# A change to a kernel

A Trainium2 kernel in raw Bass. Each change is traced through the code before it is run; then its result is given, and at the end why.

## The inputs

From the reference program:

~~~python
kernel_name = 'mk_recurrent_d2_jaxref_r8_8caf19'
~~~

The reference program's inputs, by name, type and shape:

~~~text
L0_attn_x: float32 [16, 256, 128]
L0_attn_W_w: float32 [384, 128]
L0_attn_W_b: float32 [384]
L0_attn_proj_w: float32 [128, 128]
L0_attn_proj_b: float32 [128]
L0_attn_ln_g: float32 [128]
L0_attn_ln_b: float32 [128]
L0_attn_rpb: float32 [511, 16]
L0_ffn_gate_W: float32 [128, 8]
L0_ffn_gate_b: float32 [8]
L0_ffn_W1: float32 [8, 128, 512]
L0_ffn_b1: float32 [8, 512]
L0_ffn_W2: float32 [8, 512, 128]
L0_ffn_b2: float32 [8, 128]
L1_attn_W_Q: float32 [128, 128]
L1_attn_W_K: float32 [128, 128]
L1_attn_W_V: float32 [128, 128]
L1_ffn_Wr: float32 [128, 8]
L1_ffn_rb: float32 [8]
L1_ffn_W1: float32 [8, 128, 256]
L1_ffn_W2: float32 [8, 256, 128]
L1_ffn_W3: float32 [8, 128, 256]
L1_ffn_Ws1: float32 [128, 256]
L1_ffn_Ws2: float32 [256, 128]
L1_ffn_Ws3: float32 [128, 256]
~~~

## The kernel

This version passes the check below. Parts that the changes do not touch are left out, as marked.

~~~python
from contextlib import ExitStack
import numpy as np
import concourse.bass as bass
from concourse import mybir
F32 = mybir.dt.float32
BF16 = mybir.dt.bfloat16
I32 = mybir.dt.int32
ALU = mybir.AluOpType
ACT = mybir.ActivationFunctionType
X = mybir.AxisListType.X
P = 128
B, S = 16, 256
NT = B * S // P
GT = 4
NG = NT // GT
H, HD = 16, 8
E = 8
F0 = 512
F1 = 256
SLOTS = 256
SHARED = B * S // SLOTS
ROUTED0 = (B * S + E * (SLOTS - 1)) // SLOTS
ROUTED1 = (2 * B * S + E * (SLOTS - 1)) // SLOTS
AHEAD = (4, 8)
# ... lines 25 to 36 left out
QUAD = 4
# ... lines 38 to 42 left out
FILLS0 = -(-ROUTED0 * SLOTS // (P * FILLED))
FILLS1 = ROUTED1 * SLOTS // (P * FILLED)
HALF = H // 2
SCALE0 = float(1.0 / np.sqrt(np.float32(P)))
SCALE1 = 1.0 / float(np.sqrt(P))
class Sems:
# ... lines 49 to 55 left out
    def clear(self, sp, cleared):
        for one in self.all:
            sp.sem_clear(one)
        sp.drain().then_inc(cleared, 1)
    def again(self):
        left = iter(self.all)
        return lambda: next(left)
def ids_of(R, tiles):
    return R.xn[:, tiles[0]:tiles[-1] + 1, P:P + 1].bitcast(I32)
def wait_if(eng, sem, value):
    if not isinstance(value, int) or value > 0:
        eng.wait_ge(sem, value)
# ... lines 68 to 79 stand in the diff
    per_tile = [P, NT, E]
    own = range(SHARED0)
    p_y = p_x
    def group(g):
        return slice(GT * g, GT * (g + 1))
    def sync(sp):
        for g in range(NG):
            r = g % loaded
# ... lines 88 to 90 left out
        for name in ("x_ok", "xn_ok", "prod_ok", "turned"):
            sp.wait_ge(s[name], 1)
        sp.wait_ge(s["tables_in"], 48)
        before_it.clear(sp, s["cleared"])
# ... lines 95 to 98 left out
    def turn(pe, g):
        wait_if(pe, s["xt_ok"], g - 1)
        pe.wait_ge(s["xn_ok"], GT * (g + 1))
        for k in range(GT):
            mm = pe.transpose(p_x[g % 2][:, k * P:(k + 1) * P], R.xn[:, GT * g + k, 0:P], R.ident[:])
        mm.then_inc(s["turned"], 1)
    def router(pe, g):
        pe.wait_ge(s["xt_ok"], g + 1)
        for t in range(GT * g, GT * (g + 1)):
            mm = pe.matmul(p_g[:, E * t:E * (t + 1)], R.xt[:, P * t:P * (t + 1)], R.gate_w[1][:],
                           start=True, stop=True)
        mm.then_inc(s["gated"], 1)
# ... lines 111 to 118 stand in the diff
            pe.wait_ge(s["tables_in"], 48)
            pe.wait_ge(s["cleared"], 1)
        wait_if(pe, s["read_ok"], 2 * (i - 1))
        for c in range(4):
            mm = pe.matmul(ph[u][c // 2][:, c % 2 * SLOTS:(c % 2 + 1) * SLOTS], f.w_sh[:, c * P:(c + 1) * P],
                           R.xt[:, SLOTS * i:SLOTS * (i + 1)], start=True, stop=True)
        mm.then_inc(s["up_ok"], 1)
    def down(pe, i):
# ... lines 127 to 129 left out
        for k in range(2):
            for c in range(2):
                at = c * SLOTS + k * P
                mm = pe.matmul(p_y[u][:, k * P:(k + 1) * P], hid[u][:, at:at + P],
                               f.w_sh[:, (4 + c) * P:(5 + c) * P], start=(c == 0), stop=(c == 1))
        mm.then_inc(s["down_ok"], 1)
    def tensor(pe):
        for g in range(NG):
            turn(pe, g)
            if g:
                router(pe, g - 1)
        router(pe, NG - 1)
        up(pe, 0)
# ... lines 143 to 149 stand in the diff
        r = g % loaded
        act.wait_ge(y_in[r], 16 * (g // loaded + 1))
        act.activation(y[r][:], y[r][:], ACT.Silu).then_inc(s["gate_ok"], 1)
    def normalise(act, g):
        act.wait_ge(s["shift_ok"], g + 1)
        for t in range(GT * g, GT * (g + 1)):
            act.activation(R.xn[:, t, 0:P], R.x[:, t, :], ACT.Identity, bias=shift[:, t:t + 1],
                           scale=R.rstd[:, t:t + 1]).then_inc(s["xn_ok"], 1)
# ... lines 158 to 163 stand in the diff
        wait_if(act, s["hid_ok"], i - 1)
        act.activation(pre[u][:], ph[u][1][:], ACT.Silu).then_inc(s["read_ok"], 1)
        act.activation(lin[u][:], ph[u][0][:], ACT.Copy).then_inc(s["read_ok"], 1)
    def read_y(act, i):
        act.wait_ge(s["down_ok"], i + 1)
        act.activation(f.shared[:, 2 * i:2 * i + 2, :], p_y[i % 2][:, 0:2 * P].rearrange("p (k d) -> p k d", k=2),
                       ACT.Copy).then_inc(s["y_ok"], 1)
    def scalar(act):
        for g in range(3):
            gate(act, g)
        for g in range(NG):
            normalise(act, g)
            if g + 3 < NG:
                gate(act, g + 3)
            if g:
# ... lines 179 to 184 stand in the diff
            read_y(act, i)
    def multiply(pool, g):
        r = g % loaded
        pool.wait_ge(s["gate_ok"], g + 1)
        pool.tensor_tensor(y[r][:], y[r][:], R.s[:, group(g), :], ALU.mult).then_inc(s["prod_ok"], 1)
    def inverse_std(pool, g):
        pool.wait_ge(s["mv_ok"], GT * (g + 1))
        pool.tensor_tensor(R.var_eps[:, group(g)], R.mean_var[:, group(g), 1], R.eps[:].to_broadcast([P, GT]),
                           ALU.add).then_inc(s["eps_ok"], 1)
        pool.wait_ge(s["eps_ok"], g + 1)
        pool.tensor_tensor(R.rstd[:, group(g)], R.var_eps[:, group(g)], R.neg_half[:].to_broadcast([P, GT]),
                           ALU.pow).then_inc(s["rstd_ok"], 1)
    def gpsimd(pool):
        multiply(pool, 0)
        for g in range(NG):
            if g + 1 < NG:
                multiply(pool, g + 1)
            inverse_std(pool, g)
        for i in own:
# ... lines 204 to 206 left out
            pool.tensor_tensor(hid[u][:], lin[u][:], pre[u][:], ALU.mult).then_inc(s["hid_ok"], 1)
    def vector(dve):
        done = [0]
        def step(ins):
            done[0] += 1
            ins.then_inc(s["steps"], 1)
            dve.wait_ge(s["steps"], done[0])
        def add(g):
            dve.wait_ge(s["prod_ok"], g + 1)
            dve.tensor_tensor(R.x[:, group(g), :], R.x[:, group(g), :], y[g % loaded][:], ALU.add
# ... lines 217 to 223 left out
        def shift_x(g):
            dve.wait_ge(s["rstd_ok"], g + 1)
            dve.scalar_tensor_tensor(out=shift[:, group(g)], in0=R.mean_var[:, group(g), 0], scalar=-1.0,
                                     in1=R.rstd[:, group(g)], op0=ALU.mult, op1=ALU.mult
                                     ).then_inc(s["shift_ok"], 1)
        for g in range(NG):
            add(g)
# ... lines 231 to 268 stand in the diff
            step(dve.tensor_reduce(pos_f[:], hit[:], X, ALU.add))
# ... lines 270 to 279 stand in the diff
        pool.indirect_dma_start(D["slots0"], bass.IndirectOffsetOnAxis(ap=R.pos[0][:, t:t + 1], axis=0),
                                R.xn[:, t, :], None).then_inc(R.scattered, 16)
def first_half(nc, R, D, f):
    tag = "a0_"
    quads, args, banks = H // QUAD, 3, 3
    last = B * quads
    subtracted = EXP_FIRST
    e_tiles, e_ahead, C = ROUTED0, AHEAD[0], F0 // P
    b_up = (4 + C) * P
    with ExitStack() as ctx:
# ... lines 290 to 323 left out
        hit, mask_bf = sb("hit", [P, NT, E]), sb("mask_bf", [P, E, NT], BF16)
        count, upto, slot = sb("count", [P, E, NT]), sb("upto", [P, E, NT]), sb("slot", [P, E, NT])
        over = sb("over", [P, E, B * S // SLOTS])
        total, tiles, ends, start = (sb(name, [P, E]) for name in ("total", "tiles", "ends", "start"))
        before, owner = sb("before", [P, ROUTED0, E]), sb("owner", [P, ROUTED0])
        var_eps, rstd = sb("var_eps", [P, 2]), sb("rstd", [P, 2])
        p_qk, p_misc, p_o = ps("p_qk"), ps("p_misc"), ps("p_o")
        p_s = [ps(f"p_s{r}") for r in range(banks)]
        p_t = [ps(f"p_t{r}") for r in range(2)]
        m = Middle()
        over_prob = prob_more[:].rearrange("p x c -> p (x c)")
        over_va = [va[u][:].rearrange("p a b c d e -> p (a b c d e)") for u in range(2)]
        m.y = [low[1][:], low[2][:]] + [over_prob[:, 2 * S * n:2 * S * (n + 1)].rearrange("p (t d) -> p t d", d=P)
# ... lines 337 to 348 stand in the diff
        at_x = AHEAD[1] * WCOLS1
        m.x_in = [over_stack[:, at_x + 2 * XROW * r:at_x + 2 * XROW * (r + 1)].rearrange("p (t c) -> p t c", t=2)
                  for r in range(AHEAD[1] - 1)]
        m.x_in.append(over_fill[1][:, 2 * S:2 * S + 2 * XROW].rearrange("p (t c) -> p t c", t=2))
        m.y_out = [e_ws[:, 2 * P * r:2 * P * (r + 1)].rearrange("p (t d) -> p t d", t=2) for r in range(AHEAD[1])]
# ... lines 354 to 359 stand in the diff
        m.along, m.across = (low[n][:].rearrange("p a s -> p (a s)") for n in (1, 2))
        m.qk = [over_prob[:, 2 * S * u:2 * S * (u + 1)] for u in range(2)]
        m.prob_t = [over_prob[:, 2 * S * (2 + u):2 * S * (3 + u)].rearrange("p (t k) -> p t k", t=2) for u in range(2)]
        m.top = [one.rearrange("p (n t d) -> p n t d", n=2, t=GT) for one in
                 (high[1][:].rearrange("p a s -> p (a s)"), high[2][:].rearrange("p a s -> p (a s)"), over_va[0], over_va[1])]
        m.neg_max, m.total1, m.rden = sb("neg_max", [P, 2]), sb("total1", [P, 2]), [sb(f"h_rden{u}", [P, 2]) for u in range(2)]
# ... lines 366 to 372 stand in the diff
            "xn_ok", "x_turned", "xt_ok", "gated", "w_ok", "bv_wide_ok", "bv_projected", "b_proj_ok", "residual_ok",
            "route", "mask_ok", "ranked", "counted", "routed", "owned", "fill_zero",
            "e_turned", "e_ids_ok", "e_x_ok", "e_up_ok", "e_pre_ok", "e_hid_ok", "e_down_ok", "e_y_ok", "fill_ok", "neg_ok", "biased",
            "zeros_ok", "ones_ok", "qk_mm", "part1", "part2", "part3", "rest_ok", "v_mm", "v_ok", "scored", "max_ok",
            "low_ok", "exp_ok", "turned", "prob_ok", "weighed", "o_raw_ok", "o_turned", "rden_ok", "on_ok", "on_turned",
            "o_t_ok", "projected", "y_ok", "stats_ok", "mv_ok", "eps_ok", "rstd_ok", "yg_ok", "s_ok")}
        fill_sent = sem.pair(tag + "fill_sent")
        e_w_in = [sem(f"{tag}e_w_in{r}") for r in range(e_ahead)]
        e_x_ready = [sem(f"{tag}e_x_ready{r}") for r in range(XRING)]
        x_in = [sem(f"{tag}x_in{g}") for g in range(NG)]
# ... lines 383 to 385 left out
        y = p_misc[:, S:2 * S].rearrange("p (t d) -> p t d", t=2)
# ... lines 387 to 414 left out
        def e_load_w(sp, i):
            r = i % e_ahead
            e = sp.value_load(R.tile_expert[0:1, i:i + 1], min_val=0, max_val=E - 1)
# ... lines 418 to 420 left out
            sp.dma_start(e_b_down[r][:], D["b2"][bass.ds(e, 1), :].to_broadcast([P, P])).then_inc(e_w_in[r], 16)
        def e_load_x(sp, i):
# ... lines 423 to 427 left out
            sp.dma_start(e_x_in[r][:], D["slots0"][SLOTS * i:SLOTS * (i + 1), :].rearrange("(p t) d -> p t d", p=P)
                         ).then_inc(e_x_ready[r], 16)
        @block.sync
        def _(sp):
# ... lines 432 to 436 left out
            for g in range(2, NG):
# ... lines 438 to 445 left out
            sp.dma_start(R.rb[:], wide("rb", E)).then_inc(s["c_in"], 16)
# ... lines 447 to 452 left out
            sp.wait_ge(s["owned"], 1)
# ... lines 454 to 472 left out
        def turn_x(pe, g):
            wait_if(pe, s["xt_ok"], g - 1)
            for k in range(GT):
                t = GT * g + k
                pe.wait_ge(s["xn_ok"], t + 1)
                mm = pe.transpose(p_s[g % 2][:, k * P:(k + 1) * P], R.xn[:, t, 0:P], R.ident[:])
            mm.then_inc(s["x_turned"], 1)
        def gate(pe, g):
            pe.wait_ge(s["xt_ok"], g + 1)
            if g == 0:
                pe.wait_ge(s["w_in"], 16 * 3)
            for t in range(GT * g, GT * (g + 1)):
                mm = pe.matmul(p_misc[:, E * t:E * (t + 1)], R.xt[:, P * t:P * (t + 1)], R.gate_w[0][:],
                               start=True, stop=True)
            mm.then_inc(s["gated"], 1)
        def rank(pe):
            pe.wait_ge(s["mask_ok"], 1)
            flat = mask_bf[:].rearrange("p e t -> p (e t)")
            pe.matmul(p_misc[:, 0:E * NT], R.upper_bf[:], flat, start=True, stop=True)
            pe.matmul(p_misc[:, E * NT:2 * E * NT], R.ones_bf[:], flat, start=True, stop=True).then_inc(s["ranked"], 1)
        def project_bv(pe):
            pe.wait_ge(s["bv_wide_ok"], 1)
            pe.matmul(p_t[0][:, 0:P], bv_wide[:], R.w_proj[:], start=True, stop=True).then_inc(s["bv_projected"], 1)
        def project(pe, b):
            wait_if(pe, s["part3"], b)
            if b == 0:
                pe.wait_ge(s["xt_ok"], 1)
# ... lines 500 to 502 left out
            pe.matmul(p_qk[:, 0:S], R.w_qkv[:, 0:P], R.xt[:, S * b:S * (b + 1)], start=True, stop=True)
            pe.matmul(p_qk[:, S:2 * S], R.w_qkv[:, P:2 * P], R.xt[:, S * b:S * (b + 1)], start=True, stop=True
                      ).then_inc(s["qk_mm"], 1)
        def values_in(b):
            return p_qk if b else p_o
# ... lines 508 to 515 left out
        def score(pe, m, x):
# ... lines 517 to 522 left out
            pe.matmul(p_s[n % banks][:, 0:S], q[:, P:S], k, start=True, stop=True)
            pe.matmul(p_s[n % banks][:, S:S + P], q[:, 0:P], k[:, 0:P], start=True, stop=True).then_inc(s["scored"], 1)
        def turn(pe, m, x):
# ... lines 526 to 533 left out
            r, bank = m % args, p_t[n % 2]
            pe.transpose(bank[:, 0:P], low[r][:, x, :], R.ident[:])
            pe.transpose(bank[:, P:S], high[r][:, x, 0:P], R.ident[:])
            pe.transpose(bank[:, S:S + P], high[r][:, x, P:S], R.ident[:]).then_inc(s["turned"], 1)
        def weigh(pe, m):
# ... lines 539 to 546 left out
            def early(x, start, stop):
                return pe.matmul(p_o[32 * x:32 * (x + 1), S * i2:S * (i2 + 1)], va[b % 2][:, 0, i1, i2, x, :],
                                 prob[m % 2][x][:, 0:S], start=start, stop=stop)
            def late(x):
                return pe.matmul(p_o[32 * x:32 * (x + 1), S * i2 + P:S * (i2 + 1)], va[b % 2][:, 1, i1, i2, x, :],
# ... lines 552 to 561 left out
        def turn_o(pe, b):
# ... lines 563 to 566 left out
            for q in range(2):
                for i2 in range(2):
                    at = (2 * q + i2) * P
                    mm = pe.transpose(p_misc[:, at:at + P], o_raw[:, i2, q * P:(q + 1) * P], R.ident[:])
            mm.then_inc(s["o_turned"], 1)
        def turn_on(pe, b):
            pe.wait_ge(s["on_ok"], b + 1)
            for q in range(2):
                mm = pe.transpose(p_misc[:, q * P:(q + 1) * P], o_n[:, q, :], R.ident[:])
            mm.then_inc(s["on_turned"], 1)
        def project_o(pe, b):
            pe.wait_ge(s["o_t_ok"], b + 1)
            for q in range(2):
                mm = pe.matmul(p_misc[:, S + q * P:S + (q + 1) * P], o_t[:, q * P:(q + 1) * P], R.w_proj[:],
# ... lines 581 to 591 left out
        def e_up(pe, i):
# ... lines 593 to 601 left out
            for c in range(C):
                mm = pe.matmul(e_ph[u][c // 2][:, c % 2 * SLOTS:(c % 2 + 1) * SLOTS], e_w[r][:, c * P:(c + 1) * P],
# ... lines 604 to 626 left out
        def _(pe):
# ... lines 628 to 632 left out
            for g in range(2, NG):
# ... lines 634 to 637 left out
            pe.wait_ge(s["xt_ok"], NG)
# ... lines 639 to 678 left out
        def e_x_copy(act, i):
            act.wait_ge(s["e_turned"], i + 1)
            wait_if(act, s["e_up_ok"], 2 * (i - 1))
            act.activation(e_x_t[i % 2][:], e_pt[:, 0:SLOTS], ACT.Copy).then_inc(s["e_x_ok"], 1)
# ... lines 683 to 694 left out
        def normalise_x(act, g):
            for t in range(GT * g, GT * (g + 1)):
                act.wait_ge(s["x_shift_ok"], g + 1)
                act.activation(R.xn[:, t, 0:P], R.x[:, t, :], ACT.Identity, bias=x_shift[:, t:t + 1],
                               scale=R.rstd[:, t:t + 1]).then_inc(s["xn_ok"], 1)
        def copy_xt(act, g):
            act.wait_ge(s["x_turned"], g + 1)
            act.activation(R.xt[:, GT * P * g:GT * P * (g + 1)], p_s[g % 2][:], ACT.Copy).then_inc(s["xt_ok"], 1)
# ... lines 703 to 708 left out
        def first_part(act, b):
            act.wait_ge(s["qk_mm"], b + 1)
            wait_if(act, spilled[b % 2], 48 * (b // 2))
            for k in range(2):
                act.activation(part[b % 2][:, 0, k * S:(k + 1) * S], p_qk[:, k * S:(k + 1) * S], ACT.Identity,
                               bias=R.b_qk[:, k:k + 1]).then_inc(s["part1"], 1)
        def second_part(act, b):
            act.wait_ge(s["rest_ok"], 2 * (b + 1))
            act.activation(part[b % 2][:, 1, :], p_qk[:], ACT.Copy).then_inc(s["part2"], 1)
        def read_v(act, b):
# ... lines 719 to 722 left out
            for k in range(2):
# ... lines 724 to 726 left out
                act.activation(own, values_in(b)[:, k * P:(k + 1) * P].rearrange("p (i m d) -> p i m d", i=2, d=HD),
                               ACT.Copy
# ... lines 729 to 735 left out
        def numerator(act, m, x):
            n = QUAD * m + x
            act.wait_ge(s["turned"], n + 1)
            wait_if(act, s["weighed"], m - 1)
            if x == EXP_FIRST:
                act.activation(prob[m % 2][x], p_t[n % 2][:, 0:S + P], ACT.Copy).then_inc(s["prob_ok"], 1)
            else:
                act.activation(prob[m % 2][x], p_t[n % 2][:, 0:S + P], ACT.Exp).then_inc(s["prob_ok"], 1)
        def copy_o(act, b):
            act.wait_ge(s["weighed"], quads * (b + 1))
            wait_if(act, s["o_turned"], b)
            act.activation(o_raw[:].rearrange("p i q -> p (i q)"), p_o[:], ACT.Copy).then_inc(s["o_raw_ok"], 1)
        def copy_ot(act, b):
            act.wait_ge(s["on_turned"], b + 1)
            wait_if(act, s["projected"], b)
            act.activation(o_t[:], p_misc[:, 0:S], ACT.Copy).then_inc(s["o_t_ok"], 1)
# ... lines 752 to 808 left out
        def rest(dve, b, of):
            dve.wait_ge(s["part1"], 2 * (b + 1))
            for k in of:
                cols = slice(k * S, (k + 1) * S)
                dve.scalar_tensor_tensor(out=p_qk[:, cols], in0=p_qk[:, cols], scalar=R.b_qk[:, k:k + 1],
                                         in1=part[b % 2][:, 0, cols], op0=ALU.add, op1=ALU.subtract
                                         ).then_inc(s["rest_ok"], 1)
        def third_part(dve, b):
            dve.wait_ge(s["part2"], b + 1)
            dve.tensor_tensor(part[b % 2][:, 2, :], p_qk[:], part[b % 2][:, 1, :], ALU.subtract
                              ).then_inc(s["part3"], 1)
        def row_max(dve, m, x):
            h, r = QUAD * (m % quads) + x, m % args
            n = QUAD * m + x
            if x == 0:
                wait_if(dve, s["turned"], QUAD * (m - args + 1))
# ... lines 825 to 827 left out
            for t, cols, at, out in ((1, slice(0, S), slice(0, S), high[r]), (0, slice(S, S + P), slice(P, S), low[r])):
                dve.tensor_tensor_reduce(out=out[:, x, :], in0=p_s[n % banks][:, cols], in1=bias_q[:, h, at],
                                         scale=1.0, scalar=-3.0e38, op0=ALU.add, op1=ALU.max,
                                         accum_out=top[r][:, t, x:x + 1]).then_inc(s["max_ok"], 1)
        def normalise(dve, b):
            dve.wait_ge(s["o_turned"], b + 1)
            got = p_misc[:].rearrange("p (n c) -> p n c", c=2 * HD)
            dve.reciprocal(rden[:].unsqueeze(2), got[:, :, HD:HD + 1]).then_inc(s["rden_ok"], 1)
            dve.wait_ge(s["rden_ok"], b + 1)
            wait_if(dve, s["on_turned"], b)
            dve.tensor_tensor(o_n[:].rearrange("p q (n d) -> p (q n) d", d=HD), got[:, :, 0:HD],
                              rden[:].unsqueeze(2).to_broadcast([P, 2 * H, HD]), ALU.mult).then_inc(s["on_ok"], 1)
        def residual(dve, b):
            dve.wait_ge(s["projected"], b + 1)
            dve.wait_ge(s["residual_ok"], b // 2 + 1)
            dve.tensor_tensor(y, y, R.s[:, 2 * b:2 * b + 2, :], ALU.add).then_inc(s["y_ok"], 1)
# ... lines 844 to 852 left out
        def centre(dve, b, k):
            dve.wait_ge(s["mv_ok"], 2 * (b + 1))
            dve.scalar_tensor_tensor(out=y[:, k, :], in0=y[:, k, :], scalar=mean_var[:, k, 0:1], in1=R.ln_g[:],
                                     op0=ALU.subtract, op1=ALU.mult).then_inc(s["yg_ok"], 1)
        def affine(dve, b, k):
            dve.wait_ge(s["yg_ok"], 2 * b + k + 1)
            dve.wait_ge(s["rstd_ok"], b + 1)
            dve.scalar_tensor_tensor(out=R.s[:, 2 * b + k, :], in0=y[:, k, :], scalar=rstd[:, k:k + 1], in1=R.ln_b[:],
                                     op0=ALU.mult, op1=ALU.add).then_inc(s["s_ok"], 1)
# ... lines 862 to 868 left out
        def shift_x(dve, g):
            of = slice(GT * g, GT * (g + 1))
            dve.wait_ge(s["x_rstd_ok"], g + 1)
            dve.scalar_tensor_tensor(out=x_shift[:, of], in0=R.mean_var[:, of, 0], scalar=-1.0, in1=R.rstd[:, of],
                                     op0=ALU.mult, op1=ALU.mult).then_inc(s["x_shift_ok"], 1)
        def scale_w(dve):
            dve.wait_ge(s["w_in"], 16 * 3)
            dve.tensor_scalar(R.w_qkv[:, 0:P], R.w_qkv[:, 0:P], SCALE0, None, ALU.mult).then_inc(s["w_ok"], 1)
            dve.tensor_scalar(R.b_qk[:, 0:1], R.b_qk[:, 0:1], SCALE0, None, ALU.mult).then_inc(s["w_ok"], 1)
        def widen_bv(dve):
            dve.wait_ge(s["c_in"], 16 * 8)
            dve.tensor_copy(bv_wide[:], R.b_v[:].to_broadcast([P, P])).then_inc(s["bv_wide_ok"], 1)
        def add_bv(dve):
            dve.wait_ge(s["bv_projected"], 1)
            dve.tensor_tensor(R.b_proj[:], p_t[0][:, 0:P], R.b_proj[:], ALU.add).then_inc(s["b_proj_ok"], 1)
        per_tile = [P, NT, E]
        em8 = R.expert_m8[:].unsqueeze(1).to_broadcast(per_tile)
        done = [0]
        def step(dve, ins):
            done[0] += 1
            ins.then_inc(s["route"], 1)
            dve.wait_ge(s["route"], done[0])
        def read_logits(dve):
            dve.wait_ge(s["gated"], NG)
            dve.wait_ge(s["c_in"], 16 * 8)
            step(dve, dve.tensor_tensor(R.logits[:], p_misc[:, 0:E * NT].rearrange("p (t e) -> p t e", e=E),
                                        R.gb[:].unsqueeze(1).to_broadcast(per_tile), ALU.add))
# ... lines 896 to 904 left out
        def route_mask(dve):
            dve.tensor_copy(mask_bf[:].rearrange("p e t -> p t e"), R.pick[0][:]).then_inc(s["mask_ok"], 1)
        def route_count(dve):
            dve.wait_ge(s["ranked"], 1)
            dve.tensor_copy(count[:].rearrange("p e t -> p (e t)"), p_misc[:, E * NT:2 * E * NT]).then_inc(s["counted"], 1)
# ... lines 910 to 941 left out
        def route_expert(dve):
            step(dve, dve.tensor_scalar(owner[:], owner[:], float(E - 1), None, ALU.min))
            dve.tensor_copy(R.tile_expert[0:1, 0:ROUTED0], owner[0:1, :]).then_inc(s["owned"], 1)
# ... lines 945 to 984 left out
        def e_bias(dve, i):
            r, u = i % e_ahead, i % 2
            dve.wait_ge(e_w_in[r], 32 * (i // e_ahead + 1))
            for n in range(2):
                dve.wait_ge(s["e_up_ok"], 2 * i + n + 1)
                wait_if(dve, s["e_hid_ok"], 2 * (i - 1))
                dve.tensor_tensor(e_pre[u][:, 2 * n:2 * n + 2, :], e_ph[u][n][:].rearrange("p (c s) -> p c s", c=2),
                                  e_w[r][:, b_up + 2 * n:b_up + 2 * n + 2].unsqueeze(2).to_broadcast([P, 2, SLOTS]),
                                  ALU.add).then_inc(s["e_pre_ok"], 1)
# ... lines 994 to 1063 left out
        def subtract_max(pool, m):
            r = m % args
            pool.wait_ge(s["max_ok"], 2 * (QUAD * m + subtracted))
            for t, arg, w in ((1, high[r], S), (0, low[r], P)):
                pool.tensor_tensor(arg[:, 0:subtracted, :], arg[:, 0:subtracted, :],
                                   top[r][:, t, 0:subtracted].unsqueeze(2).to_broadcast([P, subtracted, w]),
                                   ALU.subtract).then_inc(s["low_ok"], 1)
# ... lines 1071 to 1074 left out
        def rstd_x(pool, g):
            of = slice(GT * g, GT * (g + 1))
# ... lines 1077 to 1085 left out
        def mask_bias(pool, q):
            pool.wait_ge(R.bias_in[q], 16)
            of = bias_q[:, QUAD * q:QUAD * (q + 1), P:S]
            pool.affine_select(out=of, in_=of, compare_op=ALU.is_ge, fill=-BIG, base=0,
                               pattern=[[0, QUAD], [-1, P]], channel_multiplier=1).then_inc(s["biased"], 1)
        def add_b_proj(pool, g):
# ... lines 1092 to 1094 left out
            of = slice(GT * g, GT * (g + 1))
            pool.tensor_tensor(R.s[:, of, :], R.xn[:, of, 0:P], R.b_proj[:].unsqueeze(1).to_broadcast([P, GT, P]),
                               ALU.add).then_inc(s["residual_ok"], 1)
# ... lines 1098 to 1125 left out
        def _(pool):
            pool.memset(R.xn[:, :, P:XROW], 0.0).then_inc(s["flags"], 1)
            pool.memset(R.ident[:], 0.0).then_inc(s["flags"], 1)
            pool.memset(R.ones_bf[:], 1.0).then_inc(s["flags"], 1)
# ... lines 1130 to 1165 left out
            for n in range(last):
# ... lines 1167 to 1179 left out
                at, steps = n - SCATTER0, last - 2 - SCATTER0
# ... lines 1181 to 1195 left out
def second(R, D, f, m, sem, again):
    tiles, ahead, C = ROUTED1, AHEAD[1], F1 // P
    w, x_in, y_out, x_t, hid, pre = m.w, m.x_in, m.y_out, m.x_t, m.hid1, m.pre1
    along, across, qk, v, prob, decayed, prob_t = m.along, m.across, m.qk, m.v, m.prob, m.decayed, m.prob_t
    neg_max, total, rden, top, hit, best, top_logit = m.neg_max, m.total1, m.rden, m.top, m.hit, m.best, m.top_logit
    bank, ms = m.bank, m.s
    pt, ph, py = bank[0], [[bank[1], bank[2]], [bank[3], bank[4]]], [bank[5], bank[6]]
    p_v, p_a, p_b, p_s, p_p, p_o = bank[0], bank[1], bank[2], bank[3:5], bank[5:7], bank[7]
# ... lines 1204 to 1229 left out
    def load_top(sp, g):
        r = g % TOPS
        wait_if(sp, s["mixed"], GT * (g - TOPS + 1))
        for n in range(2):
            of = D["tok1"][n * B * S:(n + 1) * B * S, :].rearrange("(p t) d -> p t d", p=P)
# ... lines 1235 to 1239 left out
    def sync(sp):
        sp.wait_ge(ms["owned"], 1)
# ... lines 1242 to 1252 left out
        for r in range(ahead):
            sp.wait_ge(sent[r], 32 * len(range(r, tiles, ahead)))
# ... lines 1255 to 1263 left out
    def gpsimd(pool):
        def send_in(t, n, done):
            pool.indirect_dma_start(D["slots1"], bass.IndirectOffsetOnAxis(ap=R.pos[n][:, t:t + 1], axis=0),
                                    R.xn[:, t, :], None).then_inc(done, 16)
# ... lines 1268 to 1274 left out
        def decay_it(b):
            pool.wait_ge(s["prob_ok"], 2 * (b + 1))
            wait_if(pool, s["p_turned"], b)
            pool.tensor_tensor(decayed, prob, f.decay, ALU.mult).then_inc(s["decayed_ok"], 1)
        def gated(b):
            g, of = b // 2, slice(2 * b, 2 * b + 2)
# ... lines 1281 to 1285 left out
            pool.tensor_tensor(R.x[:, of, :], R.x[:, of, :], R.s[:, of, :], ALU.add).then_inc(s["pool_x"], 1)
# ... lines 1287 to 1293 left out
        pool.wait_ge(ms["placed"], 1)
# ... lines 1295 to 1298 left out
        pool.wait_ge(ms["placed"], 2)
# ... lines 1300 to 1333 left out
    def turn(pe, i):
# ... lines 1335 to 1341 left out
        mm.then_inc(s["turned"], 1)
# ... lines 1343 to 1366 left out
    def project(pe, b):
# ... lines 1368 to 1371 left out
        if b == FIRST:
            pe.wait_ge(s["hid_ok"], tiles - 1)
# ... lines 1374 to 1378 left out
    def values(pe, b):
        wait_if(pe, s["v_ok"], b)
        if b == FIRST:
            pe.wait_ge(s["x_ok"], tiles)
# ... lines 1383 to 1387 left out
    def score(pe, b):
# ... lines 1389 to 1391 left out
        if b == FIRST:
            pe.wait_ge(s["hid_ok"], tiles)
# ... lines 1394 to 1397 left out
    def turn_p(pe, b):
# ... lines 1399 to 1403 left out
        if b == FIRST:
            pe.wait_ge(s["y_ok"], tiles)
# ... lines 1406 to 1455 left out
    def sh_gate(act, i):
# ... lines 1457 to 1459 left out
        act.activation(pre[u].rearrange("p c s -> p (c s)"), ph[u][1][:], ACT.Silu).then_inc(s["sh_pre"], 1)
    def x_copy(act, i):
        act.wait_ge(s["turned"], i + 1)
        wait_if(act, s["up_ok"], i - 1)
        act.activation(x_t[i % 2], pt[:, 0:SLOTS], ACT.Copy).then_inc(s["x_ok"], 1)
    def gate_it(act, i):
# ... lines 1466 to 1468 left out
        act.activation(pre[u].rearrange("p c s -> p (c s)"), ph[u][1][:], ACT.Silu).then_inc(s["pre_ok"], 1)
    def read_v(act, b):
# ... lines 1471 to 1473 left out
        act.activation(v[u].rearrange("p t d -> p (t d)"), p_v[:, 0:S], ACT.Copy).then_inc(s["v_ok"], 1)
    def exponent(act, b):
# ... lines 1476 to 1478 left out
        for k in range(2):
            act.activation(prob[:, k, :], p_s[b % 2][:, k * S:(k + 1) * S], ACT.Exp, bias=neg_max[:, k:k + 1],
                           accum_out=total[:, k:k + 1]).then_inc(s["prob_ok"], 1)
# ... lines 1482 to 1487 left out
    def out(act, b):
        act.wait_ge(s["summed"], b + 1)
        act.wait_ge(s["rden_ok"], b + 1)
        for k in range(2):
            act.activation(R.s[:, 2 * b + k, :], p_o[:, k * P:(k + 1) * P], ACT.Copy,
                           scale=rden[b % 2][:, k:k + 1]).then_inc(s["s_ok"], 1)
    def gate_all(act):
        act.wait_ge(s["mixed"], NT)
        for g in GATES:
            of = slice(GT * g, GT * (g + 1))
            act.activation(f.shared[:, of, :], f.shared[:, of, :], ACT.Silu).then_inc(s["gate_ok"], 1)
# ... lines 1499 to 1528 left out
    def sh_mult(dve, i):
# ... lines 1530 to 1532 left out
        dve.tensor_tensor(hid[u].rearrange("p c s -> p (c s)"), ph[u][0][:],
                          pre[u].rearrange("p c s -> p (c s)"), ALU.mult).then_inc(s["sh_hid"], 1)
# ... lines 1535 to 1539 left out
    def mult(dve, i):
# ... lines 1541 to 1545 left out
        dve.tensor_tensor(hid[u].rearrange("p c s -> p (c s)"), ph[u][0][:],
                          pre[u].rearrange("p c s -> p (c s)"), ALU.mult).then_inc(s["hid_ok"], 1)
# ... lines 1548 to 1553 left out
    def rotate(dve, b):
        dve.wait_ge(s["qk_mm"], b + 1)
        wait_if(dve, s["qk_ok"], b)
        dve.tensor_tensor(along, p_a[:], f.cos_sin[:, 0, :], ALU.mult).then_inc(s["along_ok"], 1)
        dve.tensor_tensor(across, p_b[:], f.cos_sin[:, 1, :], ALU.mult).then_inc(s["across_ok"], 1)
    def add_across(dve, b):
        dve.wait_ge(s["across_ok"], b + 1)
        wait_if(dve, s["scored"], b - 1)
        dve.tensor_tensor(qk[b % 2], along, across, ALU.add).then_inc(s["qk_ok"], 1)
# ... lines 1563 to 1567 left out
    def decay_it(dve, b):
        dve.wait_ge(s["prob_ok"], 2 * (b + 1))
        wait_if(dve, s["p_turned"], b)
        dve.tensor_tensor(decayed, prob, f.decay, ALU.mult).then_inc(s["decayed_ok"], 1)
    def invert_total(dve, b):
        dve.wait_ge(s["prob_ok"], 2 * (b + 1))
        wait_if(dve, s["s_ok"], 2 * (b - 1))
        dve.reciprocal(rden[b % 2][:], total[:]).then_inc(s["rden_ok"], 1)
    def mix(dve, g):
        r = g % TOPS
        dve.wait_ge(top_in[r], 32 * (g // TOPS + 1))
        for k in range(GT):
            t = GT * g + k
            dve.scalar_tensor_tensor(out=f.shared[:, t, :], in0=top[r][:, 0, k, :], scalar=R.weight[0][:, t:t + 1],
                                     in1=f.shared[:, t, :], op0=ALU.mult, op1=ALU.add).then_inc(s["first_ok"], 1)
        for k in range(GT):
            t = GT * g + k
            dve.wait_ge(s["first_ok"], t + 1)
            dve.scalar_tensor_tensor(out=f.shared[:, t, :], in0=top[r][:, 1, k, :], scalar=R.weight[1][:, t:t + 1],
                                     in1=f.shared[:, t, :], op0=ALU.mult, op1=ALU.add).then_inc(s["mixed"], 1)
# ... lines 1588 to 1605 left out
    def weights(dve):
        done = [0]
        def step(ins):
            done[0] += 1
            ins.then_inc(s["steps"], 1)
            dve.wait_ge(s["steps"], done[0])
# ... lines 1612 to 1615 left out
        for n in range(2):
            dve.tensor_tensor(top_logit[n], top_logit[n], best[:], ALU.subtract).then_inc(s["diff_ok"], 1)
    def normalise(dve):
        dve.wait_ge(s["exps"], 2)
        dve.tensor_tensor(best[:], R.weight[0][:], R.weight[1][:], ALU.add).then_inc(s["steps"], 1)
        dve.wait_ge(s["steps"], 6)
        dve.reciprocal(best[:], best[:]).then_inc(s["steps"], 1)
        dve.wait_ge(s["steps"], 7)
        for n in range(2):
            dve.tensor_tensor(R.weight[n][:], R.weight[n][:], best[:], ALU.mult).then_inc(s["steps"], 1)
    def vector(dve):
# ... lines 1627 to 1640 left out
        dve.wait_ge(s["steps"], 9)
        rotations(dve, rest, False, {FIRST: (0, 1), FIRST + 1: (2, 3, 4), FIRST + 2: (5, 6, 7)})
        for n, b in enumerate(OF_DVE1):
            of = slice(2 * b, 2 * b + 2)
# ... lines 1645 to 1649 left out
            dve.tensor_tensor(R.x[:, of, :], R.x[:, of, :], R.s[:, of, :], ALU.add).then_inc(s["dve_x"], 1)
# ... lines 1651 to 1676 left out
        self.gb, self.rb = sb("gb", [P, E]), sb("rb", [P, E])
# ... lines 1678 to 1682 left out
        self.ones_bf, self.upper_bf = sb("ones_bf", [P, P], BF16), sb("upper_bf", [P, P], BF16)
        self.neg_half, self.eps, self.zeros = sb("neg_half", [P, 1]), sb("eps", [P, 1]), sb("zeros", [P, E * NT])
# ... lines 1685 to 1688 left out
        self.logits = sb("logits", [P, NT, E])
        self.weight = [sb(f"weight{n}", [P, NT]) for n in range(2)]
        self.pos = [sb(f"pos{n}", [P, NT], I32) for n in range(2)]
        self.pick = [sb(f"pick{n}", [P, NT, E]) for n in range(2)]
        self.tile_expert = sb("tile_expert", [1, ROUTED1], I32)
def build(nc, D):
    D["slots0"] = nc.dram_tensor("slots0", [FILLS0 * P * FILLED, XROW], F32, kind="Internal").ap()
    D["slots1"] = nc.dram_tensor("slots1", [ROUTED1 * SLOTS, XROW], F32, kind="Internal").ap()
    D["tok0"] = nc.dram_tensor("tok0", [B * S + FILLS0 * P * FILLED, P], F32, kind="Internal").ap()
    D["tok1"] = nc.dram_tensor("tok1", [(2 * B + ROUTED1) * S, P], F32, kind="Internal").ap()
    D["parts"] = nc.dram_tensor("parts", [2 * (3 * PARTS - 1) * P, S], BF16, kind="Internal").ap()
    with ExitStack() as ctx:
        R = Resident(nc, ctx)
        f = Second(nc, ctx)
        first_half(nc, R, D, f)
def xpos_tables():
    f = np.float32
    scale_vec = (np.arange(0, P, 2, dtype=f) + f(0.4 * P)) / f(1.4 * P)
    scale = scale_vec[None, :] ** (np.arange(S, dtype=f) / f(512.0))[:, None]
# ... lines 1708 to 1715 left out
def kernel(**inputs):
# ... lines 1717 to 1728 left out
    step = np.arange(S)
# ... lines 1730 to 1752 left out
    D = {k: nc.dram_tensor("in_" + k, v.shape, mybir.dt.from_np(v.dtype), kind="ExternalInput").ap()
         for k, v in arrays.items()}
    D["out"] = nc.dram_tensor("out_0", (B * S, P), F32, kind="ExternalOutput").ap()
# ... lines 1756 to 1759 left out
~~~

## The check

Each version is built for the chip and then run in the instruction-level simulator with its race detector on. The run must end, and the outputs must be finite and agree with the reference within bounds. A version can fail by a data race, a semaphore race, a deadlock, NaN or inf, wrong values, a read of memory that it has not written, or a refusal by the build. The simulator fills memory that was never written with NaN and refuses most reads of bytes that still belong to an earlier tile.

## Change 1, to the kernel above

~~~diff
--- before.py
+++ after.py
@@ -68,12 +68,12 @@
 def middle(R, D, f, sem, before_it, m):
     loaded = len(m.y)
     y, stats, shift, best, first, pos_f = m.y, m.stats, m.shift, m.best, m.first, m.pos_f
-    hit, chosen, sel, mask_bf, count, upto, slot = m.hit, m.chosen, m.sel, m.mask_bf, m.count, m.upto, m.slot
-    over, total, tiles, ends, start, before, owner = m.over, m.total, m.tiles, m.ends, m.start, m.before, m.owner
-    lin, pre, hid, p_x, p_g, ph = m.lin, m.pre, m.hid, m.p_x, m.p_g, m.ph
+    hit, sel, mask_bf, count1, upto, slot = m.hit, m.sel, m.mask_bf, m.count1, m.upto, m.slot
+    over, total, tiles9, ends9, start, before, owner = m.over, m.total, m.tiles9, m.ends9, m.start, m.before, m.owner
+    lin, pre, hid, p_x, p_g, p_r, ph = m.lin, m.pre, m.hid, m.p_x, m.p_g, m.p_r, m.ph
     s = {n: sem("m_" + n) for n in (
         "tables_in", "gate_ok", "prod_ok", "x_ok", "stats_ok", "mv_ok", "eps_ok", "rstd_ok", "shift_ok", "xn_ok",
-        "turned", "xt_ok", "gated", "steps", "mask_ok", "ranked", "placed", "owned", "cleared",
+        "turned", "xt_ok", "gated", "steps", "mask_ok", "ranked", "placed", "owned", "cleared", "logits_ok", "sel_ok",
         "up_ok", "read_ok", "hid_ok", "down_ok", "y_ok")}
     y_in = [sem(f"m_y_in{r}") for r in range(loaded)]
     m.s = s
@@ -111,8 +111,8 @@
     def rank(pe):
         pe.wait_ge(s["mask_ok"], 1)
         flat = mask_bf[:].rearrange("p e t -> p (e t)")
-        pe.matmul(p_g[:, 0:E * NT], R.upper_bf[:], flat, start=True, stop=True)
-        pe.matmul(p_g[:, E * NT:2 * E * NT], R.ones_bf[:], flat, start=True, stop=True).then_inc(s["ranked"], 1)
+        pe.matmul(p_r[:, 0:E * NT], R.upper_bf[:], flat, start=True, stop=True)
+        pe.matmul(p_r[:, E * NT:2 * E * NT], R.ones_bf[:], flat, start=True, stop=True).then_inc(s["ranked"], 1)
     def up(pe, i):
         u = i % 2
         if i == 0:
@@ -143,7 +143,7 @@
         for i in own:
             if i + 1 in own:
                 up(pe, i + 1)
-            if i == 3:
+            if i == 2:
                 rank(pe)
             down(pe, i)
     def gate(act, g):
@@ -158,6 +158,10 @@
     def copy_xt(act, g):
         act.wait_ge(s["turned"], g + 1)
         act.activation(R.xt[:, GT * P * g:GT * P * (g + 1)], p_x[g % 2][:], ACT.Copy).then_inc(s["xt_ok"], 1)
+    def keep_logits(act):
+        act.wait_ge(s["sel_ok"], 1)
+        act.activation(R.logits[:].rearrange("p t e -> p (t e)"), p_g[:, 0:E * NT], ACT.Copy, scale=SCALE1
+                       ).then_inc(s["logits_ok"], 1)
     def read_up(act, i):
         u = i % 2
         act.wait_ge(s["up_ok"], i + 1)
@@ -179,6 +183,7 @@
                 copy_xt(act, g - 1)
         copy_xt(act, NG - 1)
         read_up(act, 0)
+        keep_logits(act)
         for i in own:
             if i + 1 in own:
                 read_up(act, i + 1)
@@ -231,38 +236,41 @@
             if g:
                 shift_x(g - 1)
         shift_x(NG - 1)
-        dve.wait_ge(s["gated"], NG)
-        step(dve.tensor_scalar(R.logits[:], p_g[:, 0:E * NT].rearrange("p (t e) -> p t e", e=E), SCALE1, None,
-                               ALU.mult))
+        def flat(of):
+            return of.rearrange("p e t -> p (e t)")
         em8 = R.expert_m8[:].unsqueeze(1).to_broadcast(per_tile)
+        counts = count1[:, 1:E * NT + 1].rearrange("p (e t) -> p e t", e=E)
         def one_hot(out, logits):
             step(dve.tensor_reduce(best[:], logits, X, ALU.max))
             step(dve.tensor_tensor(hit[:], logits, best[:].unsqueeze(2).to_broadcast(per_tile), ALU.is_equal))
             step(dve.tensor_tensor(hit[:], hit[:], em8, ALU.mult))
             step(dve.tensor_reduce(first[:], hit[:], X, ALU.min))
             step(dve.tensor_tensor(out[:], em8, first[:].unsqueeze(2).to_broadcast(per_tile), ALU.is_equal))
-        step(dve.tensor_tensor(sel[:], R.logits[:], R.rb[:].unsqueeze(1).to_broadcast(per_tile), ALU.add))
+        dve.memset(count1[:, 0:1], 0.0).then_inc(s["steps"], 1)
+        dve.memset(tiles9[:, 0:1], 0.0).then_inc(s["steps"], 1)
+        done[0] += 2
+        dve.wait_ge(s["gated"], NG)
+        dve.scalar_tensor_tensor(out=sel[:], in0=p_g[:, 0:E * NT].rearrange("p (t e) -> p t e", e=E), scalar=SCALE1,
+                                 in1=R.rb[:].unsqueeze(1).to_broadcast(per_tile), op0=ALU.mult, op1=ALU.add
+                                 ).then_inc(s["sel_ok"], 1)
+        dve.wait_ge(s["sel_ok"], 1)
         one_hot(R.pick[0], sel[:])
         step(dve.scalar_tensor_tensor(out=sel[:], in0=R.pick[0][:], scalar=-BIG, in1=sel[:],
                                       op0=ALU.mult, op1=ALU.add))
         one_hot(R.pick[1], sel[:])
-        step(dve.tensor_tensor(chosen[:], R.pick[0][:], R.pick[1][:], ALU.add))
-        dve.tensor_copy(mask_bf[:].rearrange("p e t -> p t e"), chosen[:]).then_inc(s["mask_ok"], 1)
+        dve.tensor_tensor(mask_bf[:].rearrange("p e t -> p t e"), R.pick[0][:], R.pick[1][:], ALU.add
+                          ).then_inc(s["mask_ok"], 1)
         dve.wait_ge(s["ranked"], 1)
-        step(dve.tensor_copy(count[:].rearrange("p e t -> p (e t)"), p_g[:, E * NT:2 * E * NT]))
-        step(dve.tensor_tensor_scan(upto[:].rearrange("p e t -> p (e t)"), count[:].rearrange("p e t -> p (e t)"),
-                                    R.zeros[:], 0.0, ALU.add, ALU.add))
-        step(dve.tensor_copy(total[:, 0:1], upto[:, 0, NT - 1:NT]))
-        step(dve.tensor_tensor(total[:, 1:E], upto[:, 1:E, NT - 1], upto[:, 0:E - 1, NT - 1], ALU.subtract))
+        step(dve.tensor_copy(count1[:, 1:E * NT + 1], p_r[:, E * NT:2 * E * NT]))
+        step(dve.tensor_tensor_scan(flat(upto[:]), count1[:, 0:E * NT], R.zeros[:], 0.0, ALU.add, ALU.add))
+        step(dve.tensor_reduce(total[:], counts, X, ALU.add))
         step(dve.tensor_tensor(over[:], total[:].unsqueeze(2).to_broadcast([P, E, B * S // SLOTS]),
                                R.tile_start[:].unsqueeze(1).to_broadcast([P, E, B * S // SLOTS]), ALU.is_gt))
-        step(dve.tensor_reduce(tiles[:], over[:], X, ALU.add))
-        step(dve.tensor_tensor_scan(ends[:], tiles[:], R.zeros[:, 0:E], 0.0, ALU.add, ALU.add))
-        step(dve.tensor_tensor(start[:], ends[:], tiles[:], ALU.subtract))
-        step(dve.tensor_scalar(start[:], start[:], float(SLOTS), None, ALU.mult))
-        step(dve.tensor_tensor(start[:, 1:E], start[:, 1:E], upto[:, 0:E - 1, NT - 1], ALU.subtract))
-        step(dve.tensor_tensor(slot[:], p_g[:, 0:E * NT].rearrange("p (e t) -> p e t", e=E), upto[:], ALU.add))
-        step(dve.tensor_tensor(slot[:], slot[:], count[:], ALU.subtract))
+        step(dve.tensor_reduce(tiles9[:, 1:E + 1], over[:], X, ALU.add))
+        step(dve.tensor_tensor_scan(ends9[:], tiles9[:], R.zeros[:, 0:E + 1], 0.0, ALU.add, ALU.add))
+        step(dve.scalar_tensor_tensor(out=start[:], in0=ends9[:, 0:E], scalar=float(SLOTS), in1=upto[:, :, 0],
+                                      op0=ALU.mult, op1=ALU.subtract))
+        step(dve.tensor_tensor(slot[:], p_r[:, 0:E * NT].rearrange("p (e t) -> p e t", e=E), upto[:], ALU.add))
         step(dve.tensor_tensor(slot[:], slot[:], start[:].unsqueeze(2).to_broadcast([P, E, NT]), ALU.add))
         for n in range(2):
             step(dve.tensor_tensor(hit[:], slot[:].rearrange("p e t -> p t e"), R.pick[n][:], ALU.mult))
@@ -270,10 +278,10 @@
             dve.tensor_copy(R.pos[n][:], pos_f[:]).then_inc(s["placed"], 1)
             dve.wait_ge(s["placed"], n + 1)
         step(dve.tensor_tensor(before[:], R.tile_no[:].unsqueeze(2).to_broadcast([P, ROUTED1, E]),
-                               ends[:].unsqueeze(1).to_broadcast([P, ROUTED1, E]), ALU.is_ge))
+                               ends9[:, 1:E + 1].unsqueeze(1).to_broadcast([P, ROUTED1, E]), ALU.is_ge))
         step(dve.tensor_reduce(owner[:], before[:], X, ALU.add))
-        step(dve.tensor_scalar(owner[:], owner[:], float(E - 1), None, ALU.min))
-        dve.tensor_copy(R.tile_expert[0:1, 0:ROUTED1], owner[0:1, :]).then_inc(s["owned"], 1)
+        dve.tensor_scalar(R.tile_expert[0:1, 0:ROUTED1], owner[0:1, :], float(E - 1), None, ALU.min
+                          ).then_inc(s["owned"], 1)
     return tables, sync, tensor, scalar, gpsimd, vector
 def scatter(pool, R, D, tiles):
     for t in tiles:
@@ -337,12 +345,12 @@
                                         for n in range(2)]
         m.lin, m.pre = ([high[n][:, 2 * u:2 * u + 2, :].rearrange("p a s -> p (a s)") for u in range(2)] for n in (1, 2))
         m.hid = [over_va[0][:, 2 * S * u:2 * S * (u + 1)] for u in range(2)]
-        m.chosen, m.sel = (over_va[1][:, E * NT * u:E * NT * (u + 1)].rearrange("p (t e) -> p t e", e=E) for u in range(2))
+        m.sel = over_va[1][:, 0:E * NT].rearrange("p (t e) -> p t e", e=E)
         m.before = over_va[1][:, 2 * E * NT:2 * E * NT + ROUTED1 * E].rearrange("p (i e) -> p i e", e=E)
         m.owner = over_va[1][:, 2 * E * NT + ROUTED1 * E:2 * E * NT + ROUTED1 * (E + 1)]
         m.stats, m.shift, m.best, m.first, m.pos_f, m.hit, m.mask_bf = x_stats, x_shift, best, first, pos_f, hit, mask_bf
-        m.count, m.upto, m.slot, m.over, m.total = count, upto, slot, over, total
-        m.tiles, m.ends, m.start = tiles, ends, start
+        m.upto, m.slot, m.over, m.total, m.start = upto, slot, over, total, start
+        m.tiles9, m.ends9 = (over_va[1][:, E * NT + 16 * u:E * NT + 16 * u + E + 1] for u in range(2))
         over_stack = stacks[:].rearrange("p n c -> p (n c)")
         over_fill = [fill[u][:].rearrange("p n c -> p (n c)") for u in range(2)]
         m.w = [over_stack[:, WCOLS1 * r:WCOLS1 * (r + 1)] for r in range(AHEAD[1])]
@@ -354,6 +362,7 @@
         at_h = 2 * P * AHEAD[1]
         m.hid1, m.pre1 = ([e_ws[:, at_h + 2 * SLOTS * (2 * n + u):at_h + 2 * SLOTS * (2 * n + u + 1)]
                            .rearrange("p (c s) -> p c s", s=SLOTS) for u in range(2)] for n in range(2))
+        m.count1 = over_fill[0][:, 2 * SLOTS:2 * SLOTS + E * NT + 1]
         m.x_t = [over_fill[0][:, SLOTS * u:SLOTS * (u + 1)] for u in range(2)]
         m.v = [over_fill[1][:, 2 * P * u:2 * P * (u + 1)].rearrange("p (t d) -> p t d", t=2) for u in range(2)]
         m.prob, m.decayed = (parts[u][:, 0:2 * S].rearrange("p (t k) -> p t k", t=2) for u in range(2))
@@ -366,7 +375,7 @@
         spare = 2 * E * NT + ROUTED1 * (E + 1)
         m.top_logit = [over_va[1][:, spare + NT * u:spare + NT * (u + 1)] for u in range(2)]
         m.bank = [p_o, p_s[0], p_s[1], p_s[2], p_t[0], p_misc, p_qk, p_t[1]]
-        m.p_x, m.p_g, m.ph = [p_misc, p_qk], p_t[1], [[p_s[0], p_s[1]], [p_s[2], p_t[0]]]
+        m.p_x, m.p_g, m.p_r, m.ph = [p_misc, p_qk], p_t[1], p_o, [[p_s[0], p_s[1]], [p_s[2], p_t[0]]]
         e_pt, e_ph, e_py = p_qk, [[p_s[0], p_s[1]], [p_s[2], p_t[0]]], [p_t[1], p_o]
         s = {n: sem(tag + n) for n in (
             "w_in", "c_in", "w_x1_in", "flags", "tables", "x_stats_ok", "x_mv", "x_eps_ok", "x_rstd_ok", "x_shift_ok",
~~~

### Trace

1. Hunks in diff order.
   - Unpacking: `chosen`, `count`, `tiles`, `ends` go; `count1`, `tiles9`, `ends9`, `p_r` come; semaphores `logits_ok`, `sel_ok` are added.
   - `rank` writes `p_r` instead of `p_g`, and is issued at `i == 2` instead of 3.
   - `keep_logits` is a new ScalarE read of `p_g`, placed after `read_up(act, 0)`.
   - `vector`: logits move to ScalarE, `sel` is fused from PSUM, there are two memsets, the scans become exclusive, several operations are fused, and `tile_expert` is written by `tensor_scalar`.
   - Views: `sel` at `over_va[1]` 0:256, `tiles9` 256:265, `ends9` 272:281, `count1` at `over_fill[0]` 512:769, `p_r = p_o`.

2. Sizes. NT = 32, E = 8, E*NT = 256, ROUTED1 = 10232 // 256 = 39. `before` is 512:824, `owner` 824:863, `top_logit` 863:927. `sel`, `tiles9` and `ends9` end at 281, so none of these views overlaps another. `hid` is in `over_va[0]`. Each two-item generator feeds two names.

3. Does `count1` fit? `m.x_in` takes `over_fill[1][:, 512:512 + 2*XROW]`, and XROW is at least 129 because ids sit at column P, so a fill buffer has at least 770 columns. The end at 769 fits, given that both fills share a shape. The other view of `over_fill[0]` is `x_t`, columns 0:512, which is disjoint.

4. Can fill DMAs of the first half still touch `fill[0]` when the vector engine does `dve.memset(count1[:, 0:1], 0.0)`? The sending lines are left out. `fill_sent` belongs to the first half's semaphores, and `before_it.clear` clears those once `x_ok`, `xn_ok`, `prod_ok` and `turned` reach 1. A clear is sound only if those increments have landed. The memset comes after all eight `add(g)`, each behind `prod_ok` and the y loads. No printed line puts a fill transfer later. The exact wait is not visible, which leaves some residue.

5. Memset completion. `done[0] += 2` with two increments of `steps`. The next `step`, the first reduce in `one_hot`, waits for two more than the old count plus its own, so both memsets are counted before `count1` or `tiles9` is scanned. All increments come from one engine, so the wait has one meaning.

6. Fused `sel`. in0 is `p_g[:, 0:256]` in PSUM, in1 is `R.rb` in SBUF, so there is one PSUM input, which the Trainium skill's PSUM page allows on VectorE. It computes p_g*SCALE1 + rb, as before. `dve.wait_ge(s["sel_ok"], 1)` covers the following read. `R.rb` was already read on this engine at this place.

7. `keep_logits`. Does it collide with the vector read of bank `p_t[1]`? It waits `sel_ok` 1, raised on completion of that read. Nothing writes `p_g` in the middle after `router(NG-1)`, since `rank` moved to `p_r`. The scale is an immediate, and out and in are both [128, 256].

8. Can that wait deadlock? `sel_ok` needs `gated` = 8, which needs `xt_ok` = 8 from `copy_xt(NG-1)`, earlier on ScalarE. On TensorE `router(NG-1)` precedes `up(pe, 0)`. The vector chain to `mask_ok` needs neither `read_up(1)` nor any down. `rank` at i = 2 waits `mask_ok`, whose producers never wait on `down(2)`. i = 3 existed before, so i = 2 exists. No cycle.

9. Nobody waits on `logits_ok`. Who orders the ScalarE write of `R.logits` against the vector reads in `weights`? TensorE issues `up(3)` before `rank` at i = 2, and `up(3)` waits `read_ok` >= 2*(3-1) = 4. That fourth increment is the second activation of `read_up(act, 1)`, issued after `keep_logits` on ScalarE. Then `rank` raises `ranked`, and the vector engine waits `ranked` before the scans and so before `weights`. The link uses ScalarE's queue order; the Trainium skill's PSUM page calls it strict FIFO. The kernel leans on one engine's order the same way: the clear in `sync` takes one `xn_ok` as evidence for all earlier ScalarE compute. The edge holds through `up(3)`, not through `logits_ok`. This also orders the bank 7 read before second-half writes to it.

10. `p_r = p_o`. Last earlier users: `e_py` holds `p_o`, so routed first-half results are read from it. Those results become token rows that y loads fetch; `gate_ok`, `prod_ok`, `x_ok` and on to `mask_ok` follow, so `rank` comes after. In the middle `ph` is p_s0, p_s1, p_s2, p_t0 and `p_x`/`p_y` are p_misc, p_qk, so no other writer touches it.

11. A later user: in `second`, `pt = bank[0] = p_o`. Routed `turn` needs rows of `slots1`, scattered only after `placed`. The last `p_r` read, the slot add, is stepped before `placed`. The body of `turn` is left out, but its data depends on that scatter. `values` also uses bank 0, and at `b == FIRST` it waits `x_ok` = tiles.

12. `rank` writes 0:256 and 256:512, which is 2 KiB, one bank; both start flags are set and nothing accumulates across them, so clearing bits loses no data.

13. Arithmetic. `count1` = [0, c0..c255]; the scan over 0:256 gives exclusive sums, upto[0] = 0 and upto[255] = c0+..+c254. The old slot was rank + inclusive - count, the same value. For start, the old form was (ends - tiles)*256 minus the inclusive sum through expert e-1. The new form is `ends9[:, 0:E]`*256 - upto[:, e, 0]; for e = 0 both terms are 0, for e = 1 it is tiles0*256 minus the sum of expert 0, and e = 7 follows likewise. `ends9[:, 1:9]` equals the old `ends`. `total` reduces [P, 8, 32] to [P, 8], matching the old differences. `R.zeros` is 256 wide, enough for 9.

14. Types. `mask_bf` takes the sum of two disjoint one-hots, exact in bf16. `tensor_scalar` to int32 of min(owner, 7) writes small integers; `owner` is stepped first. Each fused operation is followed by a step or a waited semaphore before use. The removed step on logits had guarded the old `sel` input, which is now read from PSUM.

15. Removed names: `second` unpacks `hit`, `best`, `top_logit` and others, none of the dropped ones. `count`, `tiles` and `ends` stay as first-half locals. Two more semaphores is small growth.

16. Forecast. The riskiest access is the `R.logits` write with its unwaited semaphore; `up(3)` waiting `read_ok` 4 ahead of `rank` closes it. Second is `count1` in `fill[0]`, partly hidden. No certain fault appears, so a pass is expected, with a data race the likeliest alternative.

Verdict before the run: it passes the check (chance of passing: 82 in 100).

### Result

The version passed the check.

## Why change 1 passed

A near version failed with a data race:

~~~text
PsumBankConflict: PSUM bank conflict (core 0): Activation READ(a0_p_t1) and the earlier DVE READ(a0_p_t1) both use PSUM bank 7, partitions 0-31, and nothing orders them: the earlier instruction is DVE instruction #1504 and engine Activation is only synchronized with DVE instructions through #1501.
[cut]
~~~

From that version to this one:

~~~diff
--- before.py
+++ after.py
@@ -74,5 +74,5 @@
     s = {n: sem("m_" + n) for n in (
         "tables_in", "gate_ok", "prod_ok", "x_ok", "stats_ok", "mv_ok", "eps_ok", "rstd_ok", "shift_ok", "xn_ok",
-        "turned", "xt_ok", "gated", "steps", "mask_ok", "ranked", "placed", "owned", "cleared", "logits_ok",
+        "turned", "xt_ok", "gated", "steps", "mask_ok", "ranked", "placed", "owned", "cleared", "logits_ok", "sel_ok",
         "up_ok", "read_ok", "hid_ok", "down_ok", "y_ok")}
     y_in = [sem(f"m_y_in{r}") for r in range(loaded)]
@@ -160,5 +160,5 @@
         act.activation(R.xt[:, GT * P * g:GT * P * (g + 1)], p_x[g % 2][:], ACT.Copy).then_inc(s["xt_ok"], 1)
     def keep_logits(act):
-        act.wait_ge(s["gated"], NG)
+        act.wait_ge(s["sel_ok"], 1)
         act.activation(R.logits[:].rearrange("p t e -> p (t e)"), p_g[:, 0:E * NT], ACT.Copy, scale=SCALE1
                        ).then_inc(s["logits_ok"], 1)
@@ -183,6 +183,6 @@
                 copy_xt(act, g - 1)
         copy_xt(act, NG - 1)
+        read_up(act, 0)
         keep_logits(act)
-        read_up(act, 0)
         for i in own:
             if i + 1 in own:
@@ -251,6 +251,8 @@
         done[0] += 2
         dve.wait_ge(s["gated"], NG)
-        step(dve.scalar_tensor_tensor(out=sel[:], in0=p_g[:, 0:E * NT].rearrange("p (t e) -> p t e", e=E), scalar=SCALE1,
-                                      in1=R.rb[:].unsqueeze(1).to_broadcast(per_tile), op0=ALU.mult, op1=ALU.add))
+        dve.scalar_tensor_tensor(out=sel[:], in0=p_g[:, 0:E * NT].rearrange("p (t e) -> p t e", e=E), scalar=SCALE1,
+                                 in1=R.rb[:].unsqueeze(1).to_broadcast(per_tile), op0=ALU.mult, op1=ALU.add
+                                 ).then_inc(s["sel_ok"], 1)
+        dve.wait_ge(s["sel_ok"], 1)
         one_hot(R.pick[0], sel[:])
         step(dve.scalar_tensor_tensor(out=sel[:], in0=R.pick[0][:], scalar=-BIG, in1=sel[:],
~~~

The riskiest place is bank `p_t[1]`, which now has two readers on two engines: the vector engine's fused `sel` operation and the new ScalarE `keep_logits`, both taking `p_g[:, 0:E * NT]`. Reads alone are enough for a conflict: the Trainium skill's PSUM page says two different engines on one bank and quadrant collide, reads against reads included.

The passing version orders them. The `sel` operation carries `.then_inc(s["sel_ok"], 1)`, and `keep_logits` begins with `act.wait_ge(s["sel_ok"], 1)`, so ScalarE opens the bank only after the vector read has completed. `rank` now writes `p_r`, so no matmul returns to `p_g` within `middle`.

The near version had `act.wait_ge(s["gated"], NG)` instead. Both engines then waited only for TensorE, and neither for the other. The message says exactly that: Activation READ and DVE READ of `a0_p_t1`, bank 7, with Activation synchronized only through DVE #1501 while the other read is #1504. That #1504 is the `sel` operation is likely; the message does not print the instruction. The rule comes from the message and the skill page together.

`read_up(act, 0)` was also moved ahead of `keep_logits`. The wait on `sel_ok` supplies the order by itself.

The trace in hindsight. The forecast was right. Step 7 decided it: it asked whether `keep_logits` collides with the vector read of `p_t[1]` and closed it with the `sel_ok` wait, the line that separates the two versions. Step 16 ranked the `R.logits` write as riskiest instead; the near run shows the bank read was the sharper place.

Step 9 recounts correctly: `up(3)` needs `read_ok` 4, whose fourth increment follows `keep_logits` on ScalarE.

Steps 4 and 11 rested partly on left-out lines (the fill transfers, the body of `turn`). The pass settles both for the simulator; the chip was not run.

To carry over. When a change gives a PSUM bank a second reader on another engine, check that one reader waits for the other's completion; a shared wait on the matmul that filled the bank does not order two reads.
